# A change to a kernel

A Trainium2 kernel in raw Bass. Each change is traced through the code before it is run; then its result is given, and at the end why.

## The inputs

From the reference program:

~~~python
kernel_name = 'mk_recurrent_d1_jaxref_r4_1a1044'
_drawn_inputs = setup_inputs
def setup_inputs(seed: int=0):
    np.random.seed(seed)
    _w = jnp.asarray
    def _L0_attn_setup():
        import jax, jax.numpy as jnp
        import numpy as np
        BASE_THETA = 0.5
        K_DOP = 0.2
        K_NOR = 0.15
        K_SERO = 0.1
        DIM = 256
        key = jax.random.key(seed)
        ks = jax.random.split(key, 9)
        scale = 1.0 / np.sqrt(DIM)
        x = jax.random.normal(ks[0], (2, 512, DIM), dtype=jnp.float32)
        Wq = jax.random.normal(ks[1], (DIM, DIM), dtype=jnp.float32) * scale
        bq = jnp.zeros((DIM,), dtype=jnp.float32)
        Wk = jax.random.normal(ks[2], (DIM, DIM), dtype=jnp.float32) * scale
        bk = jnp.zeros((DIM,), dtype=jnp.float32)
        Wv = jax.random.normal(ks[3], (DIM, DIM), dtype=jnp.float32) * scale
        bv = jnp.zeros((DIM,), dtype=jnp.float32)
        Wo = jax.random.normal(ks[4], (DIM, DIM), dtype=jnp.float32) * scale
        bo = jnp.zeros((DIM,), dtype=jnp.float32)
        return {'x': x, 'Wq': Wq, 'bq': bq, 'Wk': Wk, 'bk': bk, 'Wv': Wv, 'bv': bv, 'Wo': Wo, 'bo': bo}
    _L0_attn_in = _L0_attn_setup()
    def _L0_ffn_setup():
        import jax, jax.numpy as jnp
        import numpy as np
        B, S, D, E, H = (4, 512, 256, 8, 1024)
        key = jax.random.key(seed)
        ks = jax.random.split(key, 7)
        scale_d = 1.0 / np.sqrt(D)
        scale_h = 1.0 / np.sqrt(H)
        return {'x': jax.random.normal(ks[0], (B, S, D), dtype=jnp.float32), 'Wr': jax.random.uniform(ks[1], (D, E), jnp.float32, -scale_d, scale_d), 'br': jnp.zeros((E,), jnp.float32), 'W1': jax.random.uniform(ks[2], (E, D, H), jnp.float32, -scale_d, scale_d), 'b1': jax.random.uniform(ks[3], (E, H), jnp.float32, -scale_d, scale_d), 'W2': jax.random.uniform(ks[4], (E, H, D), jnp.float32, -scale_h, scale_h), 'b2': jax.random.uniform(ks[5], (E, D), jnp.float32, -scale_h, scale_h)}
    _L0_ffn_in = _L0_ffn_setup()
    _d = {'L0_attn_x': _L0_attn_in['x'], 'L0_attn_Wq': _L0_attn_in['Wq'], 'L0_attn_bq': _L0_attn_in['bq'], 'L0_attn_Wk': _L0_attn_in['Wk'], 'L0_attn_bk': _L0_attn_in['bk'], 'L0_attn_Wv': _L0_attn_in['Wv'], 'L0_attn_bv': _L0_attn_in['bv'], 'L0_attn_Wo': _L0_attn_in['Wo'], 'L0_attn_bo': _L0_attn_in['bo'], 'L0_ffn_Wr': _L0_ffn_in['Wr'], 'L0_ffn_br': _L0_ffn_in['br'], 'L0_ffn_W1': _L0_ffn_in['W1'], 'L0_ffn_b1': _L0_ffn_in['b1'], 'L0_ffn_W2': _L0_ffn_in['W2'], 'L0_ffn_b2': _L0_ffn_in['b2']}
    _x0 = _d['L0_attn_x']
    _d['L0_attn_x'] = jax.random.normal(jax.random.fold_in(jax.random.key(seed), 1), (4, 1024, 256), dtype=_x0.dtype)
    del _x0
    return _d
def setup_inputs(seed=0):
    import zlib
    import numpy as np
    out = dict(_drawn_inputs(seed))
    spreads = {'L0_attn_bq': (0.0, 0.8),
     'L0_attn_bk': (0.0, 0.8),
     'L0_attn_bv': (0.0, 0.8),
     'L0_attn_bo': (0.0, 0.8),
     'L0_ffn_br': (0.0, 0.612)}
    factors = {'L0_attn_Wq': 4.104,
     'L0_attn_Wk': 3.927,
     'L0_attn_Wv': 3.808,
     'L0_attn_Wo': 3.193,
     'L0_ffn_Wr': 3.069,
     'L0_ffn_W1': 3.018,
     'L0_ffn_b1': 8.0,
     'L0_ffn_W2': 2.841,
     'L0_ffn_b2': 8.0}
    for name, (base, spread) in spreads.items():
        noise = np.random.default_rng([zlib.crc32(name.encode()), seed]).standard_normal(out[name].shape)
        drawn = base * np.exp(spread * noise) if base else spread * noise
        out[name] = jnp.asarray(drawn.astype(out[name].dtype))
    for name, factor in factors.items():
        out[name] = (out[name] * factor).astype(out[name].dtype)
    return out
~~~

## The kernel

This version passes the check below. Parts that the changes do not touch are left out, as marked.

~~~python
from contextlib import ExitStack
import concourse.bass as bass
from concourse import mybir
P = 128
F32 = mybir.dt.float32
F32R = mybir.dt.float32r
I32 = mybir.dt.int32
ALU = mybir.AluOpType
ACT = mybir.ActivationFunctionType
X = mybir.AxisListType.X
LN_EPS = 1e-5
BASE_THETA, K_SIGMOID, K_TANH, K_RELU = 0.5, 0.2, 0.15, 0.1
def block_attention_moe(nc, x, Wq, bq, Wk, bk, Wv, bv, Wo, bo, Wr, br, W1, b1, W2, b2, out):
    B, S, D = x.shape
    E, _, H = W1.shape
    DC = D // P
    HC = H // P
    TPB = S // P
    NT = B * TPB
    MAX_TILES = NT + E - 1
    HALF = S // 2
    AHEAD = 2
    TABLE = MAX_TILES + AHEAD
    SM = E + 2
    VW = D + 2
# ... lines 26 to 28 left out
    REGION = (NT + 1) * P
    sorted_x = nc.dram_tensor("sorted_x", (E * REGION, D), F32, kind="Internal").ap()
    sorted_g = nc.dram_tensor("sorted_g", (MAX_TILES * P, D), F32, kind="Internal").ap()
    with ExitStack() as ctx:
        def sb(name, shape, dt=F32):
            return ctx.enter_context(nc.sbuf_tensor(name, shape, dt))
        def sem(name):
            return ctx.enter_context(nc.semaphore(name))
        ps = ctx.enter_context(nc.psum_tensor("ps", [P, 8, 512], F32))
        ident = sb("ident", [P, P])
        before = sb("before", [P, P])
# ... lines 40 to 44 left out
        BQ, BK, BV = 0, DC, 2 * DC
# ... lines 46 to 64 left out
        slot_g = sb("slot_g", [P, NT], I32)
        first_tile = sb("first_tile", [P, E + 1], I32)
        last_tile = sb("last_tile", [P, E], I32)
        zero_row = sb("zero_row", [P, E], I32)
# ... lines 69 to 74 left out
        const_pe, const_act, const_dve = sem("const_pe"), sem("const_act"), sem("const_dve")
        zeros_ready, filled, tail_filled = sem("zeros_ready"), sem("filled"), sem("tail_filled")
        passed = sem("passed")
        var_ready, std_ready, ln_step = sem("var_ready"), sem("std_ready"), sem("ln_step")
        xn_ready, xn_kept = sem("xn_ready"), sem("xn_kept")
        lnT_done, lnT_hi, lnT_lo = sem("lnT_done"), sem("lnT_hi"), sem("lnT_lo")
        logits_done, sort_step = sem("logits_done"), sem("sort_step")
        onehot_ready, ranks_done = sem("onehot_ready"), sem("ranks_done")
        carry_ready, counts_done = sem("carry_ready"), sem("counts_done")
        slots_ready, tables_ready, slot_g_ready = sem("slots_ready"), sem("tables_ready"), sem("slot_g_ready")
        scattered = sem("scattered")
        w1_in, w2_in, b1_in, b1_ready = sem("w1_in"), sem("w2_in"), sem("b1_in"), sem("b1_ready")
        w1_split, w2_split = sem("w1_split"), sem("w2_split")
        row_in, rowT_done, rowT_hi, rowT_ready = (sem("row_in"), sem("rowT_done"), sem("rowT_hi"),
                                                  sem("rowT_ready"))
        hid_done, hid_biased, gelu_done = sem("hid_done"), sem("hid_biased"), sem("gelu_done")
        hidT_done, hidT_hi0, hidT_hi1, hidT_ready = (sem("hidT_done"), sem("hidT_hi0"), sem("hidT_hi1"),
                                                     sem("hidT_ready"))
        y_done, y_biased, y_tanh, g_ready, g_stored = (sem("y_done"), sem("y_biased"),
                                                       sem("y_tanh"), sem("g_ready"),
                                                       sem("g_stored"))
        cur_in = sem("cur_in")
        prep_done, prep_hi, prep_ready = sem("prep_done"), sem("prep_hi"), sem("prep_ready")
        c_ready = sem("c_ready")
        scores_done, tanhs_done, acts_done = sem("scores_done"), sem("tanhs_done"), sem("acts_done")
# ... lines 100 to 129 left out
        after = sb("after", [P, E, TABLE])
# ... lines 131 to 133 left out
        with ExitStack() as experts:
            def ex(name, shape, dt=F32):
                return experts.enter_context(nc.sbuf_tensor(name, shape, dt))
# ... lines 137 to 163 left out
        S_BANK, PT_BANK, O_BANK = 0, 4, 6
        HID_BANK, HT_BANK, ROW_BANK, Y_BANK = 0, 2, 4, 5
        JT, JU, JV = 4, 4, TPB // 2
        JOBS = JT + JU + JV
        JV0, JV1 = range(JT + JU, JT + JU + JV // 2), range(JT + JU + JV // 2, JOBS)
        def prep_ps(q):
            if q < JT + JU:
                return ps[:, S_BANK + q % 4, :]
            return ps[:, PT_BANK + q - (JT + JU), :]
        KA = K_SIGMOID / 2
        KT, KR = K_TANH / KA, K_RELU / KA
        def wait_apart(engine, semaphore, value):
            engine.wait_ge(semaphore, value)
            engine.sem_inc(passed, 1)
        @block.sync
        def _(sp):
# ... lines 180 to 187 left out
            with sp.Fori(0, E) as e:
                z = sp.value_load(zero_row[0:1, bass.ds(e, 1)], min_val=0, max_val=E * REGION - P)
                sp.dma_start(sorted_x[bass.ds(z, P), :], zeros[:, :]).then_inc(filled, 16)
            sp.wait_ge(filled, 16 * E)
            sp.wait_ge(scattered, 16 * NT)
            def load_row(t):
                start = sp.value_load(tile_row[0:1, bass.ds(t, 1)], min_val=0, max_val=E * REGION - P)
                sp.dma_start(row[:, :], sorted_x[bass.ds(start, P), :]).then_inc(row_in, 16)
            load_row(0)
            sp.dma_start(sorted_g[NT * P:, :].rearrange("(i p) d -> p i d", p=P),
                         zeros[:, :].rearrange("p (a d) -> p a d", a=1)
                         .to_broadcast([P, MAX_TILES - NT, D])).then_inc(tail_filled, 16)
            sp.wait_ge(rowT_done, 1)
            load_row(1)
# ... lines 202 to 206 left out
            def store_g(t):
                sp.wait_ge(g_ready, t + 1)
                sp.dma_start(sorted_g[bass.ds(t * P, P), :], g_sb[:, :]).then_inc(g_stored, 16)
            sp.wait_ge(rowT_done, 2)
            load_row(AHEAD)
# ... lines 212 to 219 left out
            def batch(b, last):
                if not last:
                    sp.wait_ge(prep_done, b * JOBS + JT)
                    sp.dma_start(xn_cur[:, :, :], xn_all[:, bass.ds(b * TPB + TPB, TPB), :]
                                 ).then_inc(cur_in, 16)
                for j in range(TPB):
                    sp.wait_ge(out_ready, b * TPB + j + 1)
                    sp.dma_start(out_rows[bass.ds(b * S + j * P, P), :], g_tile[:, j % 2, :]
                                 ).then_inc(out_sent[j % 2], 16)
                    if not (last and j + 2 >= TPB):
                        sp.dma_start(x_tile[:, j % 2, :], x_rows[bass.ds(b * S + (j + 2) * P, P), :]
                                     ).then_inc(xt_in[j % 2], 16)
            with sp.Fori(0, B - 1) as b:
                batch(b, False)
            batch(B - 1, True)
            for j in range(2):
                sp.wait_ge(out_sent[j], 16 * NT // 2)
        @block.gpsimd
        def _(pool):
            nc.gpsimd.memset(zeros[:, :], 0.0).then_inc(zeros_ready, 1)
            nc.gpsimd.memset(ident[:, :], 0.0).then_inc(pool_step, 1)
            nc.gpsimd.memset(before[:, :], 1.0).then_inc(pool_step, 1)
            pool.wait_ge(pool_step, 2)
            nc.gpsimd.affine_select(out=ident[:, :], in_=ident[:, :], compare_op=ALU.not_equal, fill=1.0,
                                    base=0, pattern=[[-1, P]], channel_multiplier=1).then_inc(masks_ready, 1)
            nc.gpsimd.affine_select(out=before[:, :], in_=before[:, :], compare_op=ALU.is_gt, fill=0.0,
                                    base=0, pattern=[[1, P]], channel_multiplier=-1).then_inc(masks_ready, 1)
            nc.gpsimd.iota(expert_id[:, :, :], pattern=[[1, E], [0, NT]], base=0, channel_multiplier=0,
                           allow_small_or_imprecise_dtypes=True).then_inc(masks_ready, 1)
            nc.gpsimd.iota(tile_id[:, :], pattern=[[1, TABLE]], base=0, channel_multiplier=0,
                           allow_small_or_imprecise_dtypes=True).then_inc(masks_ready, 1)
            def load_w1(e):
                pool.dma_start(w1_raw[:, :, :], W1[bass.ds(e, 1)].rearrange(
                    "a (c p) n -> p (a c) n", p=P)).then_inc(w1_in, 16)
            def load_w2(e):
                pool.dma_start(w2_raw[:, :, :], W2[bass.ds(e, 1)].rearrange(
                    "a (c p) n -> p (a c) n", p=P)).then_inc(w2_in, 16)
            def load_b1(e, par):
                pool.dma_start(b1_all[par][:, :], b1[bass.ds(e, 1), :].to_broadcast([P, H])).then_inc(b1_in, 16)
            def split(e, hi, lo, raw, landed, split_done):
                wait_apart(pool, landed, e * 16 + 16)
                nc.gpsimd.tensor_copy(hi[:, :, :], raw[:, :, :]).then_inc(split_done, 1)
                wait_apart(pool, split_done, e * 2 + 1)
                nc.gpsimd.tensor_tensor(lo[:, :, :], raw[:, :, :], hi[:, :, :].bitcast(F32), ALU.subtract
                                        ).then_inc(split_done, 1)
                wait_apart(pool, split_done, e * 2 + 2)
            def weights(e, par, free, more):
                if free:
                    tiles = pool.value_load(first_tile[0:1, bass.ds(e - 1, 1)], min_val=1, max_val=MAX_TILES)
                    wait_apart(pool, hid_biased, tiles * 2)
                load_b1(e, par)
                split(e, w1_hi[par], w1_lo[par], w1_raw, w1_in, w1_split)
                pool.wait_ge(b1_in, e * 16 + 16)
                pool.sem_inc(b1_ready, 1)
                if more:
                    load_w1(e + 1)
                if free:
                    wait_apart(pool, y_done, tiles)
                split(e, w2_hi[par], w2_lo[par], w2_raw, w2_in, w2_split)
                if more:
                    load_w2(e + 1)
            load_w1(0)
            load_w2(0)
            weights(0, 0, False, True)
            for b in range(B):
                pool.wait_ge(slots_ready, b + 1)
                pool.wait_ge(xn_kept, b + 1)
                for i in range(b * TPB, (b + 1) * TPB):
                    pool.indirect_dma_start(sorted_x, bass.IndirectOffsetOnAxis(ap=slot_i[:, i:i + 1], axis=0),
                                            xn_all[:, i, :], None).then_inc(scattered, 16)
            weights(1, 1, False, True)
            pool.wait_ge(tables_ready, 1)
            with pool.Fori(1, E // 2 - 1) as pair:
                for par in range(2):
                    weights(pair * 2 + par, par, True, True)
            for par in range(2):
                weights(E - 2 + par, par, True, par == 0)
            pool.sem_inc(w1_split, 2)
            pool.sem_inc(b1_ready, 1)
            total = pool.value_load(first_tile[0:1, E:E + 1], min_val=E, max_val=MAX_TILES)
            wait_apart(pool, g_stored, total * 16 + 16)
            pool.wait_ge(slot_g_ready, 1)
            def gather(n, par):
                nc.gpsimd.tensor_copy(slot_cur[:, par:par + 1], slot_g[:, bass.ds(n, 1)]).then_inc(slot_ready, 1)
                wait_apart(pool, slot_ready, n + 1)
                pool.indirect_dma_start(g_tile[:, par, :], None, sorted_g,
                                        bass.IndirectOffsetOnAxis(ap=slot_cur[:, par:par + 1], axis=0)
                                        ).then_inc(g_in[par], 16)
            for n in range(2):
                gather(n, n)
            pool.sem_inc(scaled, 2)
            def batch(b, last):
                for j in range(TPB):
# ... lines 313 to 315 left out
                    pool.wait_ge(g_in[par], turn * 16)
                    nc.gpsimd.tensor_tensor(g_tile[:, par, :], half_s[:, par, :], g_tile[:, par, :],
                                            ALU.mult).then_inc(scaled, 1)
                    pool.wait_ge(scaled, n + 3)
                    pool.wait_ge(xt_in[par], turn * 16)
                    nc.gpsimd.tensor_tensor(g_tile[:, par, :], g_tile[:, par, :], x_tile[:, par, :],
                                            ALU.add).then_inc(out_ready, 1)
                    if not (last and j + 2 >= TPB):
                        wait_apart(pool, out_sent[par], turn * 16)
                        gather(n + 2, par)
            with pool.Fori(0, B - 1) as b:
                batch(b, False)
            batch(B - 1, True)
        @block.scalar
        def _(act):
            for first, src in ((BQ, bq), (BK, bk), (BV, bv)):
                act.dma_start(bias_rows[first:first + DC, :], src.rearrange("(c p) -> c p", p=P)).then_inc(small_in, 16)
            act.dma_start(bo_row[:, :], bo.rearrange("(a d) -> a d", a=1)).then_inc(small_in, 16)
            act.dma_start(br_all[:, :], br.rearrange("(a e) -> a e", a=1).to_broadcast([P, E])).then_inc(small_in, 16)
            act.dma_start(small_w[:, :, 0:E], chunked(Wr)).then_inc(small_in, 16)
            for dst, src in ((wo_raw, Wo), (wk_raw, Wk), (wq_raw, Wq), (wv_raw, Wv)):
                act.dma_start(dst[:, :, 0:D], chunked(src)).then_inc(qkvo_in, 16)
            act.dma_start(b2_all[:, :], b2.rearrange("e (a d) -> a (e d)", a=1).to_broadcast([P, E * D])
                          ).then_inc(b2_in, 16)
            act.wait_ge(zeros_ready, 1)
            nc.scalar.activation(warm[:, 0:1], zeros[:, 0:1], ACT.Sqrt)
            act.wait_ge(const_pe, 3)
            for m in range(DC):
                nc.scalar.activation(M_hi[:, m, :], ps[:, 2 + m, 0:D], ACT.Copy)
            nc.scalar.activation(G_hi[:, :, :], ps[:, 5, :].rearrange("p (m d) -> p m d", m=DC), ACT.Copy
                                 ).then_inc(const_act, 1)
            def square_root(b):
                act.wait_ge(var_ready, b + 1)
                nc.scalar.activation(std[:, :], std[:, :], ACT.Sqrt).then_inc(std_ready, 1)
            def ln_batch(b, more):
                for q in range(4):
                    act.wait_ge(lnT_done, b * 4 + q + 1)
                    nc.scalar.activation(xnT_hi[:, q // 2, (q % 2) * HALF:(q % 2 + 1) * HALF], ps[:, q, :],
                                         ACT.Copy).then_inc(lnT_hi, 1)
                if more:
                    square_root(b + 1)
                nc.scalar.activation(xn_all[:, bass.ds(b * TPB, TPB), :], xn_cur[:, :, :], ACT.Copy
                                     ).then_inc(xn_kept, 1)
            square_root(0)
            with act.Fori(0, B - 1) as b:
                ln_batch(b, True)
            ln_batch(B - 1, False)
            def row_high(t):
                act.wait_ge(rowT_done, t + 1)
                nc.scalar.activation(rowT_h[:, :, :], ps[:, ROW_BANK, 0:D].rearrange("p (c n) -> p c n", c=DC),
                                     ACT.Copy).then_inc(rowT_hi, 1)
            def gelus(t):
                for h in range(2):
                    part = hid[:, h * HALF:(h + 1) * HALF]
                    act.wait_ge(hid_biased, t * 2 + h + 1)
                    nc.scalar.activation(part, part, ACT.Gelu).then_inc(gelu_done, 1)
            nc.scalar.activation(warm[:, 1:2], zeros[:, 0:1], ACT.Gelu)
            act.wait_ge(tables_ready, 1)
            row_high(0)
            gelus(0)
            row_high(1)
            total = act.value_load(first_tile[0:1, E:E + 1], min_val=E, max_val=MAX_TILES)
            with act.Fori(0, total) as t:
                act.wait_ge(hidT_done, t * 2 + 2)
                nc.scalar.activation(hidT_h[:, HC // 2:, :], ps[:, HT_BANK + 1, :].rearrange(
                    "p (c n) -> p c n", n=P), ACT.Copy).then_inc(hidT_hi1, 1)
                gelus(t + 1)
                row_high(t + AHEAD)
                act.wait_ge(y_biased, t + 1)
                nc.scalar.activation(y_t[:, :], y_sb[:, :], ACT.Tanh, scale=0.5).then_inc(y_tanh, 1)
            nc.scalar.activation(warm[:, 2:3], zeros[:, 0:1], ACT.Exp)
            def high(n_batch, jobs):
                for q in jobs:
                    act.wait_ge(prep_done, n_batch * JOBS + q + 1)
                    if q < JT:
                        nc.scalar.activation(xnT_hi[:, q // 2, (q % 2) * HALF:(q % 2 + 1) * HALF], prep_ps(q),
                                             ACT.Copy).then_inc(prep_hi, 1)
                    elif q < JT + JU:
                        m, h = divmod(q - JT, 2)
                        nc.scalar.activation(u_hi[:, m, h * HALF:(h + 1) * HALF], prep_ps(q), ACT.Identity,
                                             bias=r_col[:, m:m + 1]).then_inc(prep_hi, 1)
                    else:
                        i = 2 * (q - JT - JU)
                        nc.scalar.activation(v_hi[:, i:i + 2, 0:D], prep_ps(q).rearrange("p (i d) -> p i d", d=D),
                                             ACT.Copy).then_inc(prep_hi, 1)
            def tanhs(n, j, h):
                bank, cols = ps[:, S_BANK + 2 * (j % 2) + h, :], slice(h * HALF, (h + 1) * HALF)
                act.wait_ge(scores_done, n * 2 + h + 1)
                nc.scalar.activation(theta[:, j % 2, cols], bank, ACT.Tanh, bias=c_cur[:, 1, j:j + 1], scale=0.5)
                nc.scalar.activation(tanh_s[:, cols], bank, ACT.Tanh, bias=c_cur[:, 0, j:j + 1]
                                     ).then_inc(tanhs_done, 1)
            def relu(j, h):
                nc.scalar.activation(relu_s[:, h * HALF:(h + 1) * HALF], ps[:, S_BANK + 2 * (j % 2) + h, :], ACT.Relu,
                                     bias=c_cur[:, 0, j:j + 1], scale=KR).then_inc(acts_done, 1)
            def exps(n, j):
                act.wait_ge(theta_done, n + 1)
                for h in range(2):
                    part = theta[:, j % 2, h * HALF:(h + 1) * HALF]
                    nc.scalar.activation(part, part, ACT.Exp, bias=neg_max[:, j % 2, 1:2], scale=-1.0
                                         ).then_inc(exp_done, 1)
            assert KR == 1.0
            def acts(n, j):
                for h in range(2):
                    tanhs(n, j, h)
                    relu(j, h)
            def transposed_high(n, j):
                act.wait_ge(pT_done, n * 2 + 2)
                nc.scalar.activation(pT_hi[j % 2][:, TPB // 2:, :], ps[:, PT_BANK + 1, :].rearrange(
                    "p (c n) -> p c n", n=P), ACT.Copy).then_inc(pT_hi1, 1)
            def begin_batch(nb):
                act.wait_ge(c_ready, nb + 1)
                acts(nb * TPB, 0)
                high(nb, JV0)
                exps(nb * TPB, 0)
# ... lines 430 to 451 left out
        def _(pe):
            mm = nc.tensor.matmul
            def product(dst, a_hi, a_lo, b_hi, b_lo, first, last):
                mm(dst, a_hi, b_hi, start=first, stop=False)
                mm(dst, a_hi, b_lo, start=False, stop=False)
                return mm(dst, a_lo, b_hi, start=False, stop=last)
# ... lines 458 to 483 left out
            for ec in range(DC):
                mm(ps[:, 6, 0:D], bv_wide[:, ec, :], woT[:, ec, :], start=ec == 0, stop=False)
            mm(ps[:, 6, 0:D], ones[0:1, :], bo_row[:, :], start=False, stop=True).then_inc(const_pe, 1)
            pe.wait_ge(const_dve, 2)
            with pe.Fori(0, B) as b:
# ... lines 489 to 496 left out
                for i in range(TPB):
                    cols, dst = slice(i * P, (i + 1) * P), ps[:, 4, i * 2 * SM:(i + 1) * 2 * SM]
                    mm(dst, xnT_hi[:, 0, cols], R_parts[:, 0, :, :], start=True, stop=False)
                    for k in range(DC):
                        mm(dst[:, 0:SM], xnT_lo[:, k, cols], R_parts[:, k, 0, :], start=False, stop=False)
                    last = mm(dst, xnT_hi[:, 1, cols], R_parts[:, 1, :, :], start=False, stop=True)
                last.then_inc(logits_done, 1)
                ranks = ps[:, 5, 0:E * TPB]
                pe.wait_ge(onehot_ready, b + 1)
                mm(ranks, before[:, :], onehot[:, :, 1:], start=True, stop=False)
                mm(ranks, ones[:, :], running[:, :, 0:TPB], start=False, stop=True).then_inc(ranks_done, 1)
            pe.wait_ge(carry_ready, 1)
            mm(ps[:, 6, 0:E], ones[:, :], onehot[:, :, 0], start=True, stop=True).then_inc(counts_done, 1)
            def turn_row(t):
                pe.wait_ge(row_in, t * 16 + 16)
                for k in range(DC):
                    last = nc.tensor.transpose(ps[:, ROW_BANK, k * P:(k + 1) * P], row[:, k * P:(k + 1) * P],
                                               ident[:, :])
                last.then_inc(rowT_done, 1)
            def hidden(t, par):
                pe.wait_ge(rowT_ready, t + 1)
                for h in range(2):
                    for k in range(DC):
                        cols = slice(h * HALF, (h + 1) * HALF)
                        last = product(ps[:, HID_BANK + h, :], rowT_h[:, k, :], rowT_l[:, k, :],
                                       w1_hi[par][:, k, cols], w1_lo[par][:, k, cols], k == 0, k == DC - 1)
                    last.then_inc(hid_done, 1)
            def tile(t, par, next_par):
                for h in range(2):
                    pe.wait_ge(gelu_done, t * 2 + h + 1)
                    for i in range(h * 4, h * 4 + 4):
                        last = nc.tensor.transpose(ps[:, HT_BANK + h, (i % 4) * P:(i % 4 + 1) * P],
                                                   hid[:, i * P:(i + 1) * P], ident[:, :])
                    last.then_inc(hidT_done, 1)
                hidden(t + 1, next_par)
                turn_row(t + AHEAD)
                for i in range(HC):
                    if i % 4 == 0:
                        pe.wait_ge(hidT_ready, t * 2 + i // 4 + 1)
                    last = product(ps[:, Y_BANK, 0:D], hidT_h[:, i, :], hidT_l[:, i, :],
                                   w2_hi[par][:, i, :], w2_lo[par][:, i, :], i == 0, i == HC - 1)
                last.then_inc(y_done, 1)
            pe.wait_ge(tables_ready, 1)
            turn_row(0)
            pe.wait_ge(w1_split, 2)
            hidden(0, 0)
            turn_row(1)
            with pe.Fori(0, E // 2) as pair:
                for par in range(2):
                    e = pair * 2 + par
                    wait_apart(pe, w2_split, e * 2 + 2)
                    t0 = pe.value_load(first_tile[0:1, bass.ds(e, 1)], min_val=0, max_val=MAX_TILES - 1)
                    t1 = pe.value_load(last_tile[0:1, bass.ds(e, 1)], min_val=0, max_val=MAX_TILES - 1)
                    with pe.If(t0 < t1):
                        with pe.Fori(t0, t1) as t:
                            tile(t, par, par)
                    wait_apart(pe, w1_split, e * 2 + 4)
                    tile(t1, par, 1 - par)
            total = pe.value_load(first_tile[0:1, E:E + 1], min_val=E, max_val=MAX_TILES)
            wait_apart(pe, rowT_ready, total + AHEAD)
            def prepare(nb, jobs):
                for q in jobs:
                    bank = prep_ps(q)
                    if q < JT:
                        if q == 0:
                            pe.wait_ge(cur_in, nb * 16 + 16)
                        k, i0 = q // 2, (q % 2) * 4
                        for i in range(4):
                            last = nc.tensor.transpose(bank[:, i * P:(i + 1) * P],
                                                       xn_cur[:, i0 + i, k * P:(k + 1) * P], ident[:, :])
                    elif q < JT + JU:
                        if q == JT:
                            pe.wait_ge(prep_ready, nb * JOBS + JT)
                        m, h = divmod(q - JT, 2)
                        for k in range(DC):
                            rows, cols = slice(m * P, (m + 1) * P), slice(h * HALF, (h + 1) * HALF)
                            last = product(bank, M_hi[:, k, rows], M_lo[:, k, rows],
                                           xnT_hi[:, k, cols], xnT_lo[:, k, cols], k == 0, k == DC - 1)
                    else:
                        for i in range(2):
                            tile = 2 * (q - JT - JU) + i
                            cols = slice(tile * P, (tile + 1) * P)
                            for k in range(DC):
                                last = product(bank[:, i * D:(i + 1) * D], xnT_hi[:, k, cols], xnT_lo[:, k, cols],
                                               G_hi[:, k, :], G_lo[:, k, :], k == 0, k == DC - 1)
                    last.then_inc(prep_done, 1)
            def scores(n, j):
                for h in range(2):
                    for k in range(DC):
                        rows, cols = slice(j * P, (j + 1) * P), slice(h * HALF, (h + 1) * HALF)
                        last = product(ps[:, S_BANK + 2 * (j % 2) + h, :], u_hi[:, k, rows], u_lo[:, k, rows],
                                       xnT_hi[:, k, cols], xnT_lo[:, k, cols], k == 0, k == DC - 1)
                    last.then_inc(scores_done, 1)
            def transposes(n, j):
                for h in range(2):
                    pe.wait_ge(exp_done, n * 2 + h + 1)
                    for i in range(4):
                        last = nc.tensor.transpose(
                            ps[:, PT_BANK + h, i * P:(i + 1) * P],
                            theta[:, j % 2, h * HALF + i * P:h * HALF + (i + 1) * P], ident[:, :])
                    last.then_inc(pT_done, 1)
            def values(n, j):
                for i in range(TPB):
                    if i % 4 == 0:
                        pe.wait_ge(pT_ready, n * 2 + i // 4 + 1)
                    last = product(ps[:, O_BANK + j % 2, 0:VW], pT_hi[j % 2][:, i, :], pT_lo[j % 2][:, i, :],
                                   v_hi[:, i, :], v_lo[:, i, :], i == 0, i == TPB - 1)
                last.then_inc(pv_done, 1)
            def first_scores(nb):
                pe.wait_ge(prep_ready, nb * JOBS + JT + JU)
                scores(nb * TPB, 0)
                prepare(nb, JV0)
# ... lines 609 to 639 left out
        def _(dve):
            v = nc.vector
            steps = [0]
            def step(ins):
                steps[0] += 1
                ins.then_inc(dve_step, 1)
                dve.wait_ge(dve_step, steps[0])
# ... lines 647 to 674 left out
            LN_STEPS, SORT_STEPS = 3, 11
            def statistics(b):
                dve.wait_ge(x_ready, b + 1)
                for i in range(TPB):
                    last = v.bn_stats(stats[:, i, :], xn_all[:, bass.ds(b * TPB + i, 1), :])
                last.then_inc(ln_step, 1)
                wait_apart(dve, ln_step, b * LN_STEPS + 1)
                for i in range(TPB):
                    last = v.bn_aggr(mean_var[:, i, :], stats[:, i, :])
                last.then_inc(ln_step, 1)
                dve.wait_ge(ln_step, b * LN_STEPS + 2)
                v.tensor_scalar(std[:, :], mean_var[:, :, 1], LN_EPS, None, ALU.add).then_inc(var_ready, 1)
            def normalize(b):
                dve.wait_ge(std_ready, b + 1)
                v.reciprocal(rstd[:, :], std[:, :]).then_inc(ln_step, 1)
                wait_apart(dve, ln_step, b * LN_STEPS + 3)
                for i in range(TPB):
                    last = v.tensor_scalar(xn_cur[:, i, :], xn_all[:, bass.ds(b * TPB + i, 1), :],
                                           mean_var[:, i, 0:1], rstd[:, i:i + 1], ALU.subtract, ALU.mult)
                last.then_inc(xn_ready, 1)
# ... lines 695 to 701 left out
                def then(ins):
                    count[0] += 1
                    ins.then_inc(sort_step, 1)
                    wait_apart(dve, sort_step, b * SORT_STEPS + count[0])
# ... lines 706 to 732 left out
            def low_ln(b):
                for q in range(4):
                    cols = slice((q % 2) * HALF, (q % 2 + 1) * HALF)
                    dve.wait_ge(lnT_hi, b * 4 + q + 1)
                    v.tensor_tensor(xnT_lo[:, q // 2, cols], ps[:, q, :], xnT_hi[:, q // 2, cols].bitcast(F32),
                                    ALU.subtract).then_inc(lnT_lo, 1)
# ... lines 739 to 751 left out
            counts = ps[:, 6, 0:E]
            step(v.tensor_scalar(tiles_i[:, 0, :], counts, float(P - 1), None, ALU.add))
            step(v.tensor_scalar(tiles_i[:, 1, :], tiles_i[:, 0, :], 7, None, ALU.arith_shift_right))
            step(v.tensor_scalar(tiles_f[:, 0, :], tiles_i[:, 1, :], 1.0, None, ALU.max))
            step(v.tensor_tensor_scan(tiles_f[:, 1, :], ones[:, 0:E], tiles_f[:, 0, :], 0.0, ALU.mult, ALU.add))
            v.scalar_tensor_tensor(zero_row[:, :], expert_id[:, :, 0], float(REGION), counts, ALU.mult, ALU.add)
            v.memset(first_tile[:, 0:1], 0)
            v.memset(gap[:, 0:1], 0.0)
            v.tensor_copy(first_tile[:, 1:E + 1], tiles_f[:, 1, :])
            v.tensor_scalar(last_tile[:, :], tiles_f[:, 1, :], -1.0, None, ALU.add)
            v.tensor_scalar(last_used[:, :], tiles_f[:, 1, E - 1:E], -1.0, None, ALU.add)
            v.tensor_scalar(gap[:, 1:E], tiles_f[:, 0, 0:E - 1], float(-P), float(REGION), ALU.mult, ALU.add)
            step(v.tensor_tensor(tiles_f[:, 2, :], tiles_f[:, 1, :], tiles_f[:, 0, :], ALU.subtract))
            step(v.tensor_scalar(used_tile[:, :], tile_id[:, :], last_used[:, 0:1], None, ALU.min))
            step(v.tensor_tensor(after[:, :, :], over_experts(used_tile[:, :], TABLE),
                                 over_tiles(tiles_f[:, 2, :], TABLE), ALU.is_ge))
            step(v.tensor_tensor(after[:, :, :], after[:, :, :], over_tiles(gap[:, :], TABLE), ALU.mult))
            step(v.tensor_reduce(skipped[:, :], by_token(after[:, :, :]), X, ALU.add))
            v.scalar_tensor_tensor(tile_row[:, :], used_tile[:, :], float(P), skipped[:, :], ALU.mult, ALU.add
                                   ).then_inc(tables_ready, 1)
            step(v.tensor_scalar(tag_all[:, :], tag_all[:, :], float(E), None, ALU.add))
            step(v.tensor_tensor(chosen[:, :, :], over_experts(tag_all[:, :], NT), expert_id[:, :, :], ALU.is_equal))
            step(v.tensor_tensor(chosen[:, :, :], chosen[:, :, :], over_tiles(tiles_f[:, 2, :], NT), ALU.mult))
            step(v.tensor_reduce(first_slot[:, :], by_token(chosen[:, :, :]), X, ALU.add))
            v.scalar_tensor_tensor(slot_g[:, :], first_slot[:, :], float(P), rank_all[:, :], ALU.mult, ALU.add
                                   ).then_inc(slot_g_ready, 1)
            def row_low(t):
                dve.wait_ge(rowT_hi, t + 1)
                v.tensor_tensor(rowT_l[:, :, :], ps[:, ROW_BANK, 0:D].rearrange("p (c n) -> p c n", c=DC),
                                rowT_h[:, :, :].bitcast(F32), ALU.subtract).then_inc(rowT_ready, 1)
            def add_b1(t, par):
                for h in range(2):
                    cols = slice(h * HALF, (h + 1) * HALF)
                    dve.wait_ge(hid_done, t * 2 + h + 1)
                    v.tensor_tensor(hid[:, cols], ps[:, HID_BANK + h, :], b1_all[par][:, cols], ALU.add
                                    ).then_inc(hid_biased, 1)
            def tile(t, e, next_par):
                hid_bank = [ps[:, HT_BANK + h, :].rearrange("p (c n) -> p c n", n=P) for h in range(2)]
                dve.wait_ge(hidT_done, t * 2 + 1)
                v.tensor_copy(hidT_h[:, 0:4, :], hid_bank[0]).then_inc(hidT_hi0, 1)
                dve.wait_ge(hidT_hi0, t + 1)
                v.tensor_tensor(hidT_l[:, 0:4, :], hid_bank[0], hidT_h[:, 0:4, :].bitcast(F32), ALU.subtract
                                ).then_inc(hidT_ready, 1)
                dve.wait_ge(hidT_hi1, t + 1)
                v.tensor_tensor(hidT_l[:, 4:8, :], hid_bank[1], hidT_h[:, 4:8, :].bitcast(F32), ALU.subtract
                                ).then_inc(hidT_ready, 1)
                add_b1(t + 1, next_par)
                row_low(t + AHEAD)
                dve.wait_ge(y_done, t + 1)
                v.tensor_tensor(y_sb[:, :], ps[:, Y_BANK, 0:D], b2_all[:, bass.ds(e * D, D)], ALU.add
                                ).then_inc(y_biased, 1)
                dve.wait_ge(y_tanh, t + 1)
                dve.wait_ge(g_stored, t * 16 + 16)
                v.scalar_tensor_tensor(g_sb[:, :], y_t[:, :], 1.0, y_sb[:, :], ALU.add, ALU.mult
                                       ).then_inc(g_ready, 1)
            dve.wait_ge(slot_g_ready, 1)
            dve.wait_ge(b2_in, 16)
            dve.wait_ge(b1_ready, 1)
            row_low(0)
            add_b1(0, 0)
            row_low(1)
            with dve.Fori(0, E // 2) as pair:
                for par in range(2):
                    e = pair * 2 + par
                    t0 = dve.value_load(first_tile[0:1, bass.ds(e, 1)], min_val=0, max_val=MAX_TILES - 1)
                    t1 = dve.value_load(last_tile[0:1, bass.ds(e, 1)], min_val=0, max_val=MAX_TILES - 1)
                    with dve.If(t0 < t1):
                        with dve.Fori(t0, t1) as t:
                            tile(t, e, par)
                    wait_apart(dve, b1_ready, e + 2)
                    tile(t1, e, 1 - par)
            def low(nb, jobs):
                for q in jobs:
                    dve.wait_ge(prep_hi, nb * JOBS + q + 1)
                    if q < JT:
                        cols = slice((q % 2) * HALF, (q % 2 + 1) * HALF)
                        v.tensor_tensor(xnT_lo[:, q // 2, cols], prep_ps(q), xnT_hi[:, q // 2, cols].bitcast(F32),
                                        ALU.subtract).then_inc(prep_ready, 1)
                    elif q < JT + JU:
                        m, h = divmod(q - JT, 2)
                        cols = slice(h * HALF, (h + 1) * HALF)
                        v.scalar_tensor_tensor(u_lo[:, m, cols], prep_ps(q), r_col[:, m:m + 1],
                                               u_hi[:, m, cols].bitcast(F32), ALU.add, ALU.subtract
                                               ).then_inc(prep_ready, 1)
                    else:
                        i = 2 * (q - JT - JU)
                        v.tensor_tensor(v_lo[:, i:i + 2, 0:D], prep_ps(q).rearrange("p (i d) -> p i d", d=D),
                                        v_hi[:, i:i + 2, 0:D].bitcast(F32), ALU.subtract).then_inc(prep_ready, 1)
            def batch_c(nb):
                v.tensor_copy(c_cur[:, 0, :], c_all[:, bass.ds(nb * TPB, TPB)])
                v.tensor_scalar(c_cur[:, 1, :], c_all[:, bass.ds(nb * TPB, TPB)], 0.5, None, ALU.mult
                                ).then_inc(c_ready, 1)
            def thetas(n, j):
# ... lines 845 to 858 left out
            def finish(n, j):
                dve.wait_ge(pv_done, n + 1)
                v.reciprocal(rden[:, j % 2:j % 2 + 1], ps[:, O_BANK + j % 2, D:D + 1]).then_inc(rden_ready, 1)
                dve.wait_ge(rden_ready, n + 1)
                dve.wait_ge(scaled, n + 1)
                v.scalar_tensor_tensor(half_s[:, j % 2, :], ps[:, O_BANK + j % 2, 0:D], rden[:, j % 2:j % 2 + 1], attn_const[:, :],
                                       ALU.mult, ALU.add).then_inc(half_s_ready, 1)
            def transposed_parts(n, j):
                dve.wait_ge(pT_done, n * 2 + 1)
                bank = [ps[:, PT_BANK + h, :].rearrange("p (c n) -> p c n", n=P) for h in range(2)]
                hi, lo = pT_hi[j % 2], pT_lo[j % 2]
                v.tensor_copy(hi[:, 0:4, :], bank[0]).then_inc(pT_hi0, 1)
                dve.wait_ge(pT_hi0, n + 1)
                v.tensor_tensor(lo[:, 0:4, :], bank[0], hi[:, 0:4, :].bitcast(F32), ALU.subtract).then_inc(pT_ready, 1)
                dve.wait_ge(pT_hi1, n + 1)
                v.tensor_tensor(lo[:, 4:8, :], bank[1], hi[:, 4:8, :].bitcast(F32), ALU.subtract).then_inc(pT_ready, 1)
            def batch(b, last):
                for j in range(TPB):
# ... lines 877 to 903 left out
_INS = ['L0_attn_x', 'L0_attn_Wq', 'L0_attn_bq', 'L0_attn_Wk', 'L0_attn_bk', 'L0_attn_Wv', 'L0_attn_bv', 'L0_attn_Wo',
        'L0_attn_bo', 'L0_ffn_Wr', 'L0_ffn_br', 'L0_ffn_W1', 'L0_ffn_b1', 'L0_ffn_W2', 'L0_ffn_b2']
def kernel(**inputs):
# ... lines 907 to 912 left out
    for name in _INS:
        a = _np.ascontiguousarray(inputs[name])
        arrays[f"in_{name}_dram"] = a
        args.append(nc.dram_tensor(f"in_{name}_dram", a.shape, _mybir.dt.from_np(a.dtype), kind="ExternalInput").ap())
    shape = tuple(inputs['L0_attn_x'].shape)
    args.append(nc.dram_tensor("out_0_dram", shape, F32, kind="ExternalOutput").ap())
# ... lines 919 to 922 left out
~~~

## The check

Each version is built for the chip and then run in the instruction-level simulator with its race detector on. The run must end, and the outputs must be finite and agree with the reference within bounds. A version can fail by a data race, a semaphore race, a deadlock, NaN or inf, wrong values, a read of memory that it has not written, or a refusal by the build. The simulator fills memory that was never written with NaN and refuses most reads of bytes that still belong to an earlier tile.

## Change 1, to the kernel above

~~~diff
--- before.py
+++ after.py
@@ -84,6 +84,7 @@
         slots_ready, tables_ready, slot_g_ready = sem("slots_ready"), sem("tables_ready"), sem("slot_g_ready")
         scattered = sem("scattered")
         w1_in, w2_in, b1_in, b1_ready = sem("w1_in"), sem("w2_in"), sem("b1_in"), sem("b1_ready")
+        w1_high, w2_high = sem("w1_high"), sem("w2_high")
         w1_split, w2_split = sem("w1_split"), sem("w2_split")
         row_in, rowT_done, rowT_hi, rowT_ready = (sem("row_in"), sem("rowT_done"), sem("rowT_hi"),
                                                   sem("rowT_ready"))
@@ -256,26 +257,22 @@
                     "a (c p) n -> p (a c) n", p=P)).then_inc(w2_in, 16)
             def load_b1(e, par):
                 pool.dma_start(b1_all[par][:, :], b1[bass.ds(e, 1), :].to_broadcast([P, H])).then_inc(b1_in, 16)
-            def split(e, hi, lo, raw, landed, split_done):
-                wait_apart(pool, landed, e * 16 + 16)
-                nc.gpsimd.tensor_copy(hi[:, :, :], raw[:, :, :]).then_inc(split_done, 1)
-                wait_apart(pool, split_done, e * 2 + 1)
+            def low_weights(e, hi, lo, raw, high_done, split_done):
+                wait_apart(pool, high_done, e + 1)
                 nc.gpsimd.tensor_tensor(lo[:, :, :], raw[:, :, :], hi[:, :, :].bitcast(F32), ALU.subtract
                                         ).then_inc(split_done, 1)
-                wait_apart(pool, split_done, e * 2 + 2)
+                wait_apart(pool, split_done, e + 1)
             def weights(e, par, free, more):
                 if free:
                     tiles = pool.value_load(first_tile[0:1, bass.ds(e - 1, 1)], min_val=1, max_val=MAX_TILES)
                     wait_apart(pool, hid_biased, tiles * 2)
                 load_b1(e, par)
-                split(e, w1_hi[par], w1_lo[par], w1_raw, w1_in, w1_split)
+                low_weights(e, w1_hi[par], w1_lo[par], w1_raw, w1_high, w1_split)
                 pool.wait_ge(b1_in, e * 16 + 16)
                 pool.sem_inc(b1_ready, 1)
                 if more:
                     load_w1(e + 1)
-                if free:
-                    wait_apart(pool, y_done, tiles)
-                split(e, w2_hi[par], w2_lo[par], w2_raw, w2_in, w2_split)
+                low_weights(e, w2_hi[par], w2_lo[par], w2_raw, w2_high, w2_split)
                 if more:
                     load_w2(e + 1)
             load_w1(0)
@@ -294,7 +291,7 @@
                     weights(pair * 2 + par, par, True, True)
             for par in range(2):
                 weights(E - 2 + par, par, True, par == 0)
-            pool.sem_inc(w1_split, 2)
+            pool.sem_inc(w1_split, 1)
             pool.sem_inc(b1_ready, 1)
             total = pool.value_load(first_tile[0:1, E:E + 1], min_val=E, max_val=MAX_TILES)
             wait_apart(pool, g_stored, total * 16 + 16)
@@ -356,7 +353,13 @@
                     square_root(b + 1)
                 nc.scalar.activation(xn_all[:, bass.ds(b * TPB, TPB), :], xn_cur[:, :, :], ACT.Copy
                                      ).then_inc(xn_kept, 1)
+            def high_weights(e, par):
+                act.wait_ge(w1_in, e * 16 + 16)
+                nc.scalar.activation(w1_hi[par][:, :, :], w1_raw[:, :, :], ACT.Copy).then_inc(w1_high, 1)
+                act.wait_ge(w2_in, e * 16 + 16)
+                nc.scalar.activation(w2_hi[par][:, :, :], w2_raw[:, :, :], ACT.Copy).then_inc(w2_high, 1)
             square_root(0)
+            high_weights(0, 0)
             with act.Fori(0, B - 1) as b:
                 ln_batch(b, True)
             ln_batch(B - 1, False)
@@ -369,20 +372,39 @@
                     part = hid[:, h * HALF:(h + 1) * HALF]
                     act.wait_ge(hid_biased, t * 2 + h + 1)
                     nc.scalar.activation(part, part, ACT.Gelu).then_inc(gelu_done, 1)
+            high_weights(1, 1)
             nc.scalar.activation(warm[:, 1:2], zeros[:, 0:1], ACT.Gelu)
             act.wait_ge(tables_ready, 1)
             row_high(0)
             gelus(0)
             row_high(1)
-            total = act.value_load(first_tile[0:1, E:E + 1], min_val=E, max_val=MAX_TILES)
-            with act.Fori(0, total) as t:
+            def tile(t, weights=()):
                 act.wait_ge(hidT_done, t * 2 + 2)
                 nc.scalar.activation(hidT_h[:, HC // 2:, :], ps[:, HT_BANK + 1, :].rearrange(
                     "p (c n) -> p c n", n=P), ACT.Copy).then_inc(hidT_hi1, 1)
                 gelus(t + 1)
                 row_high(t + AHEAD)
+                if weights:
+                    high_weights(*weights)
                 act.wait_ge(y_biased, t + 1)
                 nc.scalar.activation(y_t[:, :], y_sb[:, :], ACT.Tanh, scale=0.5).then_inc(y_tanh, 1)
+            def bounds(e):
+                return (act.value_load(first_tile[0:1, bass.ds(e, 1)], min_val=0, max_val=MAX_TILES - 1),
+                        act.value_load(first_tile[0:1, bass.ds(e + 1, 1)], min_val=1, max_val=MAX_TILES))
+            t0, t1 = bounds(0)
+            with act.Fori(t0, t1) as t:
+                tile(t)
+            with act.Fori(0, E // 2 - 1) as pair:
+                for par in range(2):
+                    e = pair * 2 + par + 1
+                    t0, t1 = bounds(e)
+                    tile(t0, (e + 1, par))
+                    with act.If(t0 + 1 < t1):
+                        with act.Fori(t0 + 1, t1) as t:
+                            tile(t)
+            t0, t1 = bounds(E - 1)
+            with act.Fori(t0, t1) as t:
+                tile(t)
             nc.scalar.activation(warm[:, 2:3], zeros[:, 0:1], ACT.Exp)
             def high(n_batch, jobs):
                 for q in jobs:
@@ -538,19 +560,19 @@
                 last.then_inc(y_done, 1)
             pe.wait_ge(tables_ready, 1)
             turn_row(0)
-            pe.wait_ge(w1_split, 2)
+            pe.wait_ge(w1_split, 1)
             hidden(0, 0)
             turn_row(1)
             with pe.Fori(0, E // 2) as pair:
                 for par in range(2):
                     e = pair * 2 + par
-                    wait_apart(pe, w2_split, e * 2 + 2)
+                    wait_apart(pe, w2_split, e + 1)
                     t0 = pe.value_load(first_tile[0:1, bass.ds(e, 1)], min_val=0, max_val=MAX_TILES - 1)
                     t1 = pe.value_load(last_tile[0:1, bass.ds(e, 1)], min_val=0, max_val=MAX_TILES - 1)
                     with pe.If(t0 < t1):
                         with pe.Fori(t0, t1) as t:
                             tile(t, par, par)
-                    wait_apart(pe, w1_split, e * 2 + 4)
+                    wait_apart(pe, w1_split, e + 2)
                     tile(t1, par, 1 - par)
             total = pe.value_load(first_tile[0:1, E:E + 1], min_val=E, max_val=MAX_TILES)
             wait_apart(pe, rowT_ready, total + AHEAD)
~~~

### Trace

1. Hunks in order.
 - New semaphores `w1_high`, `w2_high`.
 - Pool: `split` becomes `low_weights`. The Pool high copy and the Pool waits on `w1_in`/`w2_in` go, and so does `wait_apart(pool, y_done, tiles)`. `w1_split`/`w2_split` now rise by 1 per expert, not 2. The closing `sem_inc(w1_split, 2)` becomes 1.
 - Scalar: new `high_weights(e, par)` writes `w1_hi[par]` and `w2_hi[par]` from `w1_raw`, `w2_raw`. It is called for expert 0 after `square_root(0)` and for expert 1 before the Gelu warm-up.
 - Scalar: the loop `Fori(0, total)` is split by expert through `bounds`. The first tile of experts 1..6 also calls `high_weights(e + 1, par)`.
 - PE: the waits on `w1_split` and `w2_split` are rescaled.

2. Counts. E = 8. Pool gives 8 increments of `w1_split` plus 1, so 9. PE waits 1 before `hidden(0, 0)`, then `e + 2`: 2 for e = 0, 6 for e = 4, 9 for e = 7. Each value e+2 means that the low part of expert e+1 is done, and 9 is met by the closing increment. `w2_split` is awaited at `e + 1`: 1 to 8, and 8 increments exist. `b1_ready` is untouched at 9. The counts agree.

3. Expert indices on scalar. The pair loop runs 0..2, so e = `pair * 2 + par + 1` is 1..6, and `high_weights` gets 2..7. Its buffer index is `par`: for pair 0, par 0, the target is expert 2, buffer 0; for pair 2, par 1, it is expert 7, buffer 1. Pool's `weights(pair * 2 + par, par, ...)` and the last two calls use the same parity. With 0 and 1 done early, every expert gets exactly one high copy. Tiles: expert 0 covers [0, first_tile[1]), experts 1..6 their ranges, expert 7 up to first_tile[8]. That is the old `total`, in the same order.

4. Can the raw buffers be overwritten while scalar still reads them? `load_w1(e + 1)` follows `wait_apart(pool, split_done, e + 1)`, which follows the Pool subtraction, which follows `wait_apart(pool, high_done, e + 1)`, incremented by the scalar copy itself. Both readers are finished before the DMA is issued. The same chain holds for `w2_raw`. Pool no longer waits for landing directly, but scalar waits for the full `e * 16 + 16` and Pool follows scalar. Only one load per semaphore is in flight, so no intermediate count is misread.

5. Does scalar overwrite `w1_hi`/`w2_hi` while PE reads them for expert f-2? The copy for f sits in scalar's tile t0 = first_tile[f-1]. The last tile of f-2 is t0-1. Scalar's previous tile waited `y_biased` >= t0, which DVE increments after `y_done` >= t0, the last matmul of the y product for t0-1. Hidden for t0-1 precedes that on PE, and the Trainium skill's TensorE page states that matmuls start and complete in program order. Both hi buffers are free.

6. The removed `y_done` wait protected `w2_lo[par]`. Pool now writes it after `w2_high` >= f+1. That increment follows the scalar chain of step 5, which includes `y_done` >= t0, and t0 equals the removed `tiles` = first_tile[f-1]. `w1_lo` and `b1_all` keep the wait on `hid_biased` at `tiles * 2`. The protection has moved and still holds.

7. Start-up. Scalar's `high_weights(0, 0)` needs only `load_w1(0)` and `load_w2(0)`, issued by Pool before `weights(0, ...)`. Pool then does both low parts and issues loads for expert 1. Scalar's LN loop waits on `lnT_done`, which needs no weights. `high_weights(1, 1)` waits 32 on both loads, and these are issued before the scatters. Pool's `weights(1, 1, ...)` then finds `w1_high` = 2. No cycle appears in the printed lines.

8. Steady state, expert e = f-1 with several tiles, e.g. t0 = 8, t1 = 11. PE runs `tile(8)` inside the `If` with no wait on `w1_split`. Scalar passes `hidT_done` >= 18, `gelus(9)`, `row_high(10)`, then copies f. Its loads were issued by Pool during `weights(f-1)`, needing `w1_high`/`w2_high` >= f, given one expert earlier. Pool finishes the low part and `w1_split` reaches f+1 = e+2, so PE goes on to `tile(11)`. With two tiles (8, 9) the first tile still runs before the wait, so it also moves.

9. What if expert e has one tile, t0 = t1? Then PE skips the `If` and stands at `wait_apart(pe, w1_split, e + 2)` before any transpose of t0. That value needs scalar's `high_weights(e + 1)`, which sits behind `act.wait_ge(hidT_done, t * 2 + 2)` for t = t0, incremented only by PE's `tile(t0)`. This is a cycle: PE waits on Pool, Pool on scalar, scalar on PE. It exists for e = 1..6. Expert 0 escapes, since expert 1 is copied early, and expert 7 escapes, since the ninth increment needs no copy. In the old code Pool made the copy with no wait on tile t0.

10. Does the data give an expert of 1..6 one tile? That takes at most 128 tokens. There are 4 x 1024 = 4096 tokens, mean 512 (4 tiles) per expert. If routing acts on the normalised row, the logit spread is 3.069 / 16 / sqrt(3) x 16, about 1.77; the bias spread is 0.612, about 0.35 of it. An expert whose share falls from 1/8 to 1/32 needs a logit lag near 0.8 spreads, a bias about 2.3 deviations low. For six experts that is some 6 percent. The unluckiest of eight typically gets near 200 tokens, two tiles. The drawn bias cannot be evaluated here.

11. Operand legality. Scalar Copy into the hi buffers follows the form already used for `xnT_hi` and `hidT_h`. 2048 elements per partition is below the 64K free limit. Pool touches SBUF only. Two more semaphores stay below the 256 on the core, of which some are reserved. `value_load` on scalar with `first_tile` comes after `tables_ready`, and index e+1 tops out at 8, inside E+1 columns. Every expert has at least one tile by `ALU.max` with 1.0, so the unguarded loops have a trip, and `Fori(t0 + 1, t1)` is guarded.

12. Reuse of expert memory by later tensors lies partly in lines left out. Scalar's last raw read, for expert 7, precedes Pool's last low part, so anything ordered after the split is ordered after the copy too.

13. Weighing. No race or wrong value follows from the printed lines: the riskiest new access is scalar's overwrite of `w2_hi[par]`, closed by `act.wait_ge(y_biased, t + 1)` of the preceding tile. The one fault is the data-dependent deadlock of step 9, which needs an expert with at most 128 tokens. With a mean of 512 that is unlikely, so a pass is forecast, with a hang as the alternative.

Verdict before the run: it passes the check (chance of passing: 76 in 100).

### Result

The version deadlocked.

~~~text
DeadlockException: Deadlock detected!
simulate(): machine quiescent with 6 timeline(s) still parked — deadlock:
  Core 0: PL waits for ACT, ACT waits for PE, PE waits for PL.
  The program has branches, so an instruction said to be still to come may never run.
  Core 0: PL is stuck at I-642 (EventSemaphore, just before kernel.py:262): w1_high (Sem140) is 7 and must be >= 8. ACT I-1170 (Activation, kernel.py:358) adds 1 on each pass of its loop, and ACT is stuck in that loop at I-1239; 1 more instruction would add to it.
  Core 0: ACT is stuck at I-1239 (Activation, kernel.py:383): hidT_done (Sem151) is 60 and must be >= 62. PE I-1892 (Matmult, kernel.py:550) adds 1 on each pass of its loop, and PE is stuck in that loop at I-1955; 7 more instructions would add to it.
  Core 0: PE is stuck at I-1955 (EventSemaphore, just before kernel.py:550): w1_split (Sem142) is 7 and must be >= 8. PL I-643 (TensorTensor, kernel.py:262) would add 1, but comes 1 instruction after I-642, where PL is stuck; 1 more instruction would add to it.
  Core 0: DVE is stuck at I-3721 (EventSemaphore, just before kernel.py:813): b1_ready (Sem139) is 7 and must be >= 8. PL I-647 (EventSemaphore, just before kernel.py:262) would add 1, but comes 3 instructions after I-642, where PL is stuck; 1 more instruction would add to it.
  Core 0: SP is stuck at I-159 (EventSemaphore, just before kernel.py:195): rowT_done (Sem145) is 32 and must be >= 33. PE I-1921 (Matmult, kernel.py:535) adds 1 on each pass of its loop, and PE is stuck in that loop at I-1955; 3 more instructions would add to it.
~~~

## Trying a fix

Step 9 found this cycle: ACT's `hidT_done` 60 against 62 is t = 30; Pool's `w1_high` 7 against 8 and PE's `w1_split` 7 against 8 are e = 6 with one tile. The copy must precede any wait on that expert's own tile.

~~~diff
--- before.py
+++ after.py
@@ -379,5 +379,5 @@
             gelus(0)
             row_high(1)
-            def tile(t, weights=()):
+            def tile(t):
                 act.wait_ge(hidT_done, t * 2 + 2)
                 nc.scalar.activation(hidT_h[:, HC // 2:, :], ps[:, HT_BANK + 1, :].rearrange(
@@ -385,6 +385,4 @@
                 gelus(t + 1)
                 row_high(t + AHEAD)
-                if weights:
-                    high_weights(*weights)
                 act.wait_ge(y_biased, t + 1)
                 nc.scalar.activation(y_t[:, :], y_sb[:, :], ACT.Tanh, scale=0.5).then_inc(y_tanh, 1)
@@ -399,5 +397,6 @@
                     e = pair * 2 + par + 1
                     t0, t1 = bounds(e)
-                    tile(t0, (e + 1, par))
+                    high_weights(e + 1, par)
+                    tile(t0)
                     with act.If(t0 + 1 < t1):
                         with act.Fori(t0 + 1, t1) as t:
~~~

The copy for e + 1 now needs only its loads, which Pool issues after the low parts of expert e. The preceding scalar tile still waits `y_biased` >= t0, so both high buffers and `w2_lo` are free. All counts and space stay as they were. The remaining risk is the phase after the experts, which the hang kept from running and whose memory reuse lies partly in left-out lines; a pass is likely. Chance of passing: 86 in 100.

The patched version passed the check.

The run confirms that with the copy ahead of `tile(t0)` the cycle is gone and the phase after the experts also passes; the patched version was not run on a chip. The patch cures the fault. "Must precede" is too strong: the second-weight copy could stay late, and PE's `w1_split` wait could instead follow the transposes, with the first copy before `gelus(t + 1)`.

## Why change 1 failed

The deciding rule comes from the code: a wait must not precede work on which its own increment depends. In the kernel before change 1, Pool made the high copies itself, and its waits on `hid_biased` and `y_done` were for earlier tiles. The Trainium skill's hang page lists an unsatisfiable set of waits as a cause of hangs, so a chip would hang on these inputs.

The trace in hindsight. Step 9 was right down to the engines: "PE waits on Pool, Pool on scalar, scalar on PE." Step 10 put the chance of a one-tile expert among experts 1..6 at "some 6 percent", and on these inputs expert 6 has one tile. It assumed a distribution for the router's shares without evaluating the drawn bias. Its own estimate, that the least-used expert "typically gets near 200 tokens", stood close to the limit of 128, so the margin was thin. Step 13 then called the case "unlikely".

The printed code shows that one-tile experts are an expected case: `ALU.max` with 1.0 gives even an empty expert one tile, PE guards with `pe.If(t0 < t1)`, and the new scalar code guards with `act.If(t0 + 1 < t1)`. A change that hangs in a case the kernel provides for is faulty, whether or not the drawn inputs reach that case; here they did.

The counts of step 2 and the buffer protection of steps 5 and 6 hold against the code, and the protection also covers the patched version, where the copy still follows the preceding tile's wait on `y_biased`.

To carry over. When work moves to another engine around a loop whose trip count comes from the data, trace the shortest trip count the code allows (here one tile) through every cross-engine wait. A cycle there is a fault of the kernel, although only inputs that reach that count make a run hang.
